# A change to a kernel

A Trainium2 kernel in raw Bass. Each change is traced through the code before it is run; then its result is given, and at the end why.

## The inputs

The reference program's inputs, by name, type and shape:

~~~text
x: float32 [625, 1024]
src: int32 [20625]
dst: int32 [20625]
edge_type_8: int32 [20625]
L0_gnn_weight: float32 [8, 1024, 1024]
L0_gnn_root: float32 [1024, 1024]
L0_gnn_bias: float32 [1024]
L0_gnn_w_gate: float32 [2048, 1024]
L0_gnn_b_gate: float32 [1024]
L0_ffn_weight_int8: int8 [1024, 1024]
L0_ffn_weight_scale: float32 [1024, 1]
L0_ffn_bias: float32 [1024]
L1_gnn_W: float32 [1024, 1024]
L1_gnn_b: float32 [1024]
L1_ffn_router_w: float32 [1024, 8]
L1_ffn_w1: float32 [8, 1024, 256]
L1_ffn_b1: float32 [8, 256]
L1_ffn_w2: float32 [8, 256, 1024]
L1_ffn_b2: float32 [8, 1024]
L1_ffn_sw1: float32 [1024, 256]
L1_ffn_sb1: float32 [256]
L1_ffn_sw2: float32 [256, 1024]
L1_ffn_sb2: float32 [1024]
~~~

## The kernel

This version passes the check below. Parts that the changes do not touch are left out, as marked.

~~~python
from contextlib import ExitStack
import numpy as np
import concourse.bass as bass
from concourse import mybir
F32 = mybir.dt.float32
F32R = mybir.dt.float32r
BF16 = mybir.dt.bfloat16
I32 = mybir.dt.int32
I8 = mybir.dt.int8
ALU = mybir.AluOpType
ACT = mybir.ActivationFunctionType
AX = mybir.AxisListType.X
N, D, R, E = 625, 1024, 8, 20625
P, C = 125, 5
NPAD = 626
HV = ((0, 314), (314, 312))
RI = R * N
TILES = 165
TG = 5
TK = E // TILES
NG = TILES // TG
DUMMY = C * 128 * RI
ACCN = 128 * 25008
EARLIER = 1024.0
CAP = 196
HC = CAP // 2
# ... lines 27 to 32 left out
RT = 10
SW = 2048
NHE = 6
NB = 8
WINDOWS = (0, 4)
HALF = (slice(0, 512), slice(512, D))
# ... lines 39 to 41 left out
    def up(self, *events):
        self.n += self.step
        for ev in events:
            self.value_of[ev] = (self.sem, self.n)
        return self.sem, self.step
# ... lines 47 to 49 left out
    def wait_ge(self, sem, value):
        if self.had.get(id(sem), 0) < value:
            self.had[id(sem)] = value
            self.e.wait_ge(sem, value)
# ... lines 54 to 62 left out
class Banks:
# ... lines 64 to 66 left out
        self.turn, self.held, self.freed, self.of = 0, {}, [()] * NB, {}
    def take(self, name, *freed):
        while self.turn % NB in self.held.values():
            self.turn += 1
        b = self.turn % NB
        self.turn += 1
        self.held[name] = self.of[name] = b
        old = self.freed[b]
        self.freed[b] = freed or old
        return b, old
    def drop(self, *names):
        for name in names:
            del self.held[name]
def gnn_ffn_kernel(nc, x, src, dst, typ, w_root, w_rel, w_gate, w_gnn, w_e1, w_e2, w_s1, w_s2, w_int8,
# ... lines 81 to 83 left out
    eod = nc.dram_tensor("eo_scratch", (NS7 + 128, D), F32, kind="Internal").ap()
    keyd = nc.dram_tensor("key_scratch", (TILES, 128), F32, kind="Internal").ap()
# ... lines 86 to 89 left out
    with ExitStack() as ctx:
# ... lines 91 to 103 left out
        xTh = sb("xTh", [128, 8, NPAD], F32R)
        xTl = sb("xTl", [128, 8, NPAD], F32R)
        sb("holex", [128, 2 * C * D - 16 * NPAD], F32)
        Uw = sb("U", [128, C, D], F32)
# ... lines 108 to 110 left out
        EOs = sb("EOs", [HC, 3, D], F32, phx)
# ... lines 112 to 115 left out
        BAw = sb("BA", [128, D], F32)
        BBw = sb("BB", [128, D], F32)
        U, XL, BA, BB = Uw[0:P], XLw[0:P], BAw[0:P], BBw[0:P]
        ident = sb("ident", [128, 128], F32)
        identb = sb("identb", [128, 128], BF16)
        onesf = sb("onesf", [128, 128], F32)
        ones2 = sb("ones2", [P, 2], F32R)
# ... lines 123 to 140 left out
        ps = ctx.enter_context(nc.psum_tensor("ps", [128, NB, 512], F32))
# ... lines 142 to 150 left out
        er = [sb(f"er{i}", [TK, TILES], I32, ph0) for i in range(3)]
        kr = sb("kr", [TK, TILES], F32, ph0)
        kc = sb("kc", [128, TILES], F32, ph0)
        krT = sb("krT", [128, 2, 128], F32, ph0)
# ... lines 155 to 161 left out
        Z = sb("Z", [128, ACCN // 2048], F32, ph0)
        sb("hole0", [128, 1960], F32, ph0)
        Hp = sb("Hp", [128, NHE, 2, 512], F32R, ph0)
# ... lines 165 to 214 left out
        def count(name, step=1):
            counts.append(Count(ctx.enter_context(nc.semaphore(name)), value_of, step))
            return counts[-1]
        def at(*event):
            return value_of[event] if known else value_of.get(event, (None, 0))
        product = count("products_done")
        a_hi, v_lo, p_lo = count("act_high_parts"), count("dve_low_parts"), count("pool_low_parts")
        a_row, v_row, p_row = count("act_done"), count("dve_done"), count("pool_done")
        a_out, v_out = count("act_evicted"), count("dve_evicted")
        f_pe, f_dve = count("many_products"), count("many_dve")
# ... lines 225 to 230 stand in the diff
        d_kr = [count(f"key_rows{i}", 16) for i in range(4)]
        d_acc = count("adj_added", 16)
        d_he = [count(f"h_out{i}", 16) for i in range(NHE)]
        d_adj = [count(f"adj_in{i}", 16) for i in range(2)]
        d_h = [count(f"h_in{i}", 16) for i in range(RT)]
        d_xl = count("x_again", 16)
        d_fa, d_fh, d_gr = (count(f"{n}", 16) for n in ("many_adj", "many_h", "rest_in"))
        d_sm, d_b2, d_w8 = count("router_in", 16), count("b2_in", 16), count("int8_in", 16)
        d_lane = count("lanes_padded", 16)
# ... lines 240 to 245 stand in the diff
        groups, tiles, tile = [], [], {}
        def group(source, rows, *names):
            for t, name in enumerate(names):
                tile[name] = len(tiles)
                tiles.append((len(groups), t, rows))
            groups.append((source, rows, len(names)))
        for q in range(4):
            group(w_root[q], 128, *[("root", q // 2, q % 2 * 4 + t) for t in range(4)])
        for q in range(4 * R):
            group(w_rel[q], 128, *[("rel", q // 4, q % 4 // 2, q % 2 * 4 + t) for t in range(4)])
        for hf in range(2):
# ... lines 257 to 263 left out
        for hf in range(2):
# ... lines 265 to 277 left out
        unit_tile = lambda unit, hf, k: tile[("root", hf, k) if unit == 0 else ("rel", unit - 1, hf, k) if unit <= R else ("zx", hf, k)]
        G0, S1 = tile["gnn", 0, 0], tile["s1", 0]
        pool_lo = [*range(G0 + 2, G0 + 10)]
        def places(i):
            g, t, rows = tiles[i]
            return stage[0:rows, g % 2, t * 512:(t + 1) * 512], rh[0:rows, i % RT, :], rl[0:rows, i % RT, :]
        def high_parts(e, on, to, split):
            for i in range(split[0], min(to, len(tiles))):
                if tiles[i][0] is None:
                    continue
                s, h, _ = places(i)
                on.wait_ge(*at("loaded", tiles[i][0]))
# ... lines 290 to 307 left out
        x_stat = lambda k, c: (xTh[:, k, c * P:(c + 1) * P], xTl[:, k, c * P:(c + 1) * P])
# ... lines 309 to 312 left out
        adjacency = lambda r: accd[0:DUMMY, :].rearrange("(c p f) o -> p c (f o)", c=C, p=128)[:, :, r * N:(r + 1) * N]
        acr = [a[:].rearrange("p (c i) -> p c i", c=C) for a in acb]
        keep = [sm[:, 7, :], sm[:, 4, :]]
        whole, rest = whole_[:, 0:C, 0:N], rest_[:, 0:C, 0:N]
# ... lines 317 to 319 left out
        gathered = [Uw[:, i, :] for i in range(C)] + [G[:, i, :] for i in range(7, 10)] + [BAw[:], BBw[:]]
        own_order = [(0, 0), (1, 0), (0, 1), (1, 1), (2, 0), (2, 1), (3, 0), (3, 1), (4, 0), (4, 1)]
        xe_row = lambda n, j: (2 * (n % 2) + j, n * CAP + j * HC)
        own_tile = lambda j, hf: len(tiles) + 2 * j + hf
# ... lines 324 to 329 stand in the diff
                source, rows, n = groups[g]
                name = next(k for k, i in tile.items() if tiles[i][0] == g)
                if g >= 2:
                    for i in range(len(tiles)):
                        if tiles[i][0] == g - 2:
                            on.wait_ge(*at("hi", i))
                            on.wait_ge(*at("lo", i))
                if name[0] == "gate" and g <= tiles[tile["gate", 0, 4]][0]:
                    on.wait_ge(*at("zx copied", 1))
                if g in (tiles[tile["e1", 2, 0]][0], tiles[tile["e2", 0, 0, 0]][0]):
# ... lines 340 to 353 stand in the diff
            def adjacency_in(r):
                on.wait_ge(*at("added", TILES - 1))
# ... lines 356 to 360 left out
            def h_in(r, hf):
                for k in range(C):
                    i = tile["h", r, hf, k]
# ... lines 364 to 370 stand in the diff
                    e.dma_start(*zeros[g - 12]).then_inc(*d_slot.up(("slot zero",)))
            h_in(0, 0)
# ... lines 373 to 375 left out
            for r in range(1, R):
# ... lines 377 to 380 left out
                if r == 2:
                    on.wait_ge(*at("unit", R + 1, 1, C - 1))
# ... lines 383 to 397 left out
            load(first("gnn", 1, 0))
            load(first("gnn", 1, 4))
            on.wait_ge(*at("ffn scaled", C - 1, 1))
            e.dma_start(BAw[:], nbias.partition_broadcast(128)).then_inc(*d_ba.up(("nbias",)))
            for g in range(first("s1", 0), first("s1", 0) + 9):
                load(g)
# ... lines 404 to 418 stand in the diff
                    for rows in (slice(0, 112), slice(112, P)):
                        e.dma_start(out_v[rows, c, HALF[hf]], X[rows, c, HALF[hf]]).then_inc(*d_out.up(("out",)))
            on.wait_ge(*at("out"))
        def tensor(e, on):
            def turn(name, c, source, *ready):
                for q in range(2):
                    b, freed = banks.take((name, "turn", c, q), (name, "lo", c, q))
                    for ev in (*ready, *freed):
                        on.wait_ge(*at(*ev))
                    on.wait_ge(*at("ident"))
# ... lines 429 to 431 left out
                    ins.then_inc(*product.up((name, "turned", c, q)))
                    banks.drop((name, "turn", c, q))
            def three(b, i, stats, first, last):
                rows = tiles[i][2]
# ... lines 436 to 441 left out
            def by_tile(name, first, K, stat, freed, ready=(), also=None):
                took = [banks.take((*name, c), freed(c)) for c in range(C)]
                for k in range(K):
                    for c, (b, old) in enumerate(took):
                        on.wait_ge(*at("lo", first + k))
                        for ev in (*ready, *(old if k == 0 else ())):
                            on.wait_ge(*at(*ev))
                        ins = three(b, first + k, stat(k, c), k == 0, k == K - 1)
                        if k == K - 1:
                            ins.then_inc(*product.up((*name, c), *([("used", first + k)] if c == C - 1 else [])))
                        elif c == C - 1:
                            ins.then_inc(*product.up(("used", first + k)))
                    if also:
                        also(k)
                banks.drop(*[(*name, c) for c in range(C)])
            def by_chunk(name, first, K, stat, freed, ready, between, middle):
                took = [banks.take((*name, c), freed(c)) for c in range(C)]
                for c, (b, old) in enumerate(took):
                    for k in range(K):
                        on.wait_ge(*at("lo", first + k))
                        for ev in (*ready(c), *(old if k == 0 else ())):
                            on.wait_ge(*at(*ev))
                        ins = three(b, first + k, stat(k, c), k == 0, k == K - 1)
                        if k == K - 1:
                            ins.then_inc(*product.up((*name, c), *([("used", first + k)] if c == C - 1 else [])))
                        elif c == C - 1:
                            ins.then_inc(*product.up(("used", first + k)))
                        if k == K // 2:
                            middle(c)
                    between(c)
# ... lines 472 to 485 stand in the diff
                    freed = lambda c, unit=unit, hf=hf: ("u" if unit == 0 else "he", unit, c, hf) if unit else ("u", 0, c, hf)
                    first = unit_tile(unit, hf, 0)
                    if unit == 0 and hf == 0:
                        by_chunk(("unit", 0, 0), first, 8, x_stat, freed, lambda c: (("n1", "lo", c, 1),), nothing,
# ... lines 490 to 496 stand in the diff
                b, freed = banks.take(("counts", r), ("numbers", r))
                on.wait_ge(*at("sources summed", r))
                on.wait_ge(*at("ones2"))
                for ev in freed:
                    on.wait_ge(*at(*ev))
                for c in range(C):
                    ins = e.matmul(ps[0:P, b, 2 * c:2 * c + 2], Sr[:, r % 2, c * P:(c + 1) * P], ones2[:], start=True, stop=True)
                ins.then_inc(*product.up(("counts", r)))
                banks.drop(("counts", r))
            def most_turned(k):
                if k == 3:
# ... lines 508 to 511 left out
                    e.transpose(ps[0:1, b, 0:P], qs[:, 4:5], ident[0:P, 0:P]).then_inc(*product.up(("most turned",)))
# ... lines 513 to 531 left out
            by_chunk(("gate", 0), tile["gate", 0, 0], 8, u_stat, lambda c: ("z", 0, c), lambda c: (("un", "lo", c, 1),),
                     lambda c: u_turn(C - 1) if c == 0 else None, nothing)
            end_chunks(("gate", 0))
            by_chunk(("gate", 1), tile["gate", 1, 0], 8, u_stat, lambda c: ("z", 1, c), lambda c: (), nothing, nothing)
# ... lines 536 to 643 left out
            def expert_turn(n):
                for j in range(2):
                    q, _ = xe_row(n, j)
# ... lines 647 to 765 left out
        def many_products(e, on, freed):
            for ev in [*many_starts, *freed]:
                on.wait_ge(*at(*ev))
            for r in range(R):
# ... lines 770 to 781 left out
                for hf in range(2):
                    for way in (5, 6):
                        edges = acb[1][0:P, :] if way == 5 else Ar[:, 0, :, :].rearrange("p c i -> p (c i)").bitcast(F32)
# ... lines 785 to 812 left out
        def scalar(e, on):
            split = [0]
            highs = lambda to: high_parts(e, on, to, split)
            def root(name, c):
                on.wait_ge(*at(name, "mv", c))
                on.wait_ge(*at("eps"))
                e.activation(sm[:, 0, c:c + 1], mv[:, c, 1:2], ACT.Sqrt, bias=epst[:, 0:1]).then_inc(*a_row.up((name, "root", c)))
            def norm(name, c, *ready):
                on.wait_ge(*at(name, "shift", c))
                for ev in ready:
                    on.wait_ge(*at(*ev))
                e.activation(U[:, c, :], X[:, c, :], ACT.Identity, bias=sm[:, 2, c:c + 1], scale=sm[:, 3, c:c + 1]).then_inc(*a_row.up((name, "norm", c)))
            def turned(name, c, th, *over):
                for q in range(2):
                    b = banks.of[name, "turn", c, q]
                    on.wait_ge(*at(name, "turned", c, q))
                    for ev in over:
# ... lines 830 to 840 stand in the diff
                    on.wait_ge(*at("equal", g - 4))
                e.dma_start(KR[:, g % 4, :], keyflat[g * TG * 128:(g + 1) * TG * 128].partition_broadcast(128)).then_inc(*d_kr[g % 4].up(("kr", g)))
            def adjacency_copy(r):
# ... lines 844 to 848 left out
                    on.wait_ge(*at("zx copied", 0))
                if r >= 2:
# ... lines 851 to 886 stand in the diff
                    if unit and unit <= R:
                        for c in range(C):
                            on.wait_ge(*at("unit", unit, hf, c))
                            if s + c >= NHE:
                                on.wait_ge(*at("he slot", s + c - NHE))
                            on.wait_ge(*at("rows below"))
                            e.copy(Hp[0:P, (s + c) % NHE, 0, :], ps[0:P, banks.of["unit", unit, hf, c], :]).then_inc(*a_out.up(("he high", unit, c, hf)))
                        for c in range(C):
                            on.wait_ge(*at("he", unit, c, hf))
                            e.dma_start(h_part(unit - 1, hf, c), Hp[:, s % NHE, :, :].bitcast(F32).rearrange("p a n -> p (a n)")).then_inc(
# ... lines 897 to 899 left out
            for hf in range(2):
                for c in range(C):
                    on.wait_ge(*at("he", R + 1, c, hf))
                    on.wait_ge(*at("unit", R + 1, 1, C - 1))
                    e.copy(ZX[:, c, HALF[hf]], zx_place(c, hf)).then_inc(*a_row.up(("zx copied", hf)))
# ... lines 905 to 912 left out
            highs(tile["gate", 0, 5])
# ... lines 914 to 916 left out
            highs(tile["gate", 0, 0] + RT)
# ... lines 918 to 920 left out
            for c in range(C):
                on.wait_ge(*at("un", "turned", c, 1))
                e.activation(U[:, c, :], U[:, c, :], ACT.Tanh).then_inc(*a_row.up(("tanh", c)))
            for c in range(C):
                on.wait_ge(*at("spread", R - 1, 1, C - 1))
                on.wait_ge(*at("xn", c))
                e.activation(X[:, c, :], XL[:, c, :], ACT.Identity, bias=mv[:, c, 0:1], scale=keep[1][:, c:c + 1]).then_inc(*a_row.up(("x plus xn", c)))
            highs(tile["gate", 1, 0] + RT)
            on.wait_ge(*at("degree"))
            e.activation(deg[:, 1, :], deg[:, 0, :], ACT.Sqrt).then_inc(*a_row.up(("degree root",)))
            for c in range(C):
                root("n2", c)
# ... lines 933 to 935 left out
            for k in range(1, 8):
                on.wait_ge(*at("w8"))
                on.wait_ge(*at("gate", 1, C - 1))
                e.copy(Wb[:, k, :], w8(k)).then_inc(*a_row.up(("wb", k)))
            for c in (1, 3, 4):
# ... lines 941 to 947 stand in the diff
                    turned("n3", c - 2, xTh)
                on.wait_ge(*at("adj turned", c))
                for n, (i, j) in enumerate(swaps(c)):
                    e.copy(part_of(AT, j, i), ps[0:P, banks.of["adj turn", c, n // 4], n % 4 * P:n % 4 * P + P]).then_inc(*a_out.up(("at", c)))
                root("n3", c)
                if c < C - 1:
                    norm("n3", c)
            def g_high(c, hf):
                on.wait_ge(*at("g", c, hf))
                on.wait_ge(*at("inverse root"))
                on.wait_ge(*at("ffn", C - 1, 1))
                e.activation(gh[:, c, HALF[hf]], U[:, c, HALF[hf]], ACT.Copy, scale=deg[:, 3, c:c + 1]).then_inc(*a_row.up(("g high", c, hf)))
# ... lines 960 to 999 left out
            def routed_out(n):
                for t in range(4):
                    highs(tile["e2", n, t // 2, t % 2] + RT)
                if n == 7:
                    for hf in range(2):
                        for j in range(2):
# ... lines 1006 to 1008 left out
                            e.copy(rh[0:HC, i % RT, :], ps[0:HC, banks.of["out", 7, j, hf], :]).then_inc(*a_out.up(("own high", j, hf)))
                    return
                for j in range(2):
                    m = 2 * n + j
                    for hf in range(2):
# ... lines 1014 to 1016 left out
                        if m >= 3:
                            on.wait_ge(*at("eo out", (m - 3) // 2, (m - 3) % 2))
                        e.copy(EOs[:, m % 3, HALF[hf]], ps[0:HC, banks.of["out", n, j, hf], :]).then_inc(*a_out.up(("eo", n, j, hf)))
            logits(0)
            turned("n4", C - 2, xTh)
            turned("n4", C - 1, xTh)
            logits(1)
            on.wait_ge(*at("b2"))
            e.copy(b2s[:], EOs[0:K2, 0, :]).then_inc(*a_row.up(("b2 high",)))
            on.wait_ge(*at("centred"))
            e.activation(ga[2][:], ga[1][:], ACT.Exp).then_inc(*a_row.up(("exp",)))
# ... lines 1028 to 1036 stand in the diff
            for n in range(6):
                routed_in(n + 1)
                slots(n + 2)
                if n == 4:
# ... lines 1041 to 1043 left out
                    for j in range(2):
                        e.copy(S7[:, j, 0:4 * P], ps[0:HC, banks.of["s7", j], 0:4 * P]).then_inc(*a_out.up(("S7", j)))
                    e.copy(S7[:, :, 4 * P:N], ps[0:HC, banks.of["s7", 2], 0:2 * P].rearrange("p (j n) -> p j n", j=2)).then_inc(*a_out.up(("S7", 2)))
# ... lines 1047 to 1050 left out
        def vector(e, on):
            split = [0]
            lows = lambda to: low_parts(e, on, to, split, v_lo)
# ... lines 1054 to 1078 left out
            def turned(name, c, th, tl):
                for q in range(2):
                    b = banks.of[name, "turn", c, q]
                    h, l = (t[:, 4 * q:4 * q + 4, c * P:(c + 1) * P] for t in (th, tl))
                    on.wait_ge(*at(name, "hi", c, q))
                    e.tensor_tensor(l, ps[:, b, 0:4 * P].rearrange("p (k n) -> p k n", k=4), h.bitcast(F32), ALU.subtract).then_inc(
                        *v_out.up((name, "lo", c, q)))
            def n1(c):
                stats("n1", c, 0, U, ("x", c))
                stats("n1", c, 1, U)
                begin("n1", c)
                finish("n1", c, U, False)
            def key_window(g):
                cols = slice(g * TG, (g + 1) * TG)
                on.wait_ge(*at("kr", g))
                on.wait_ge(*at("key columns"))
                on.wait_ge(*at("later"))
                if g:
                    on.wait_ge(*at("cnt", g - 1))
                for j in range(TG):
                    t, j0 = g * TG + j, (TG - 1 - j) * 128
                    e.scalar_tensor_tensor(out=EQ[:, j, :], in0=KR[:, g % 4, :], scalar=kc[:, t:t + 1], in1=later[:, j0:j0 + TG * 128],
                                           op0=ALU.is_equal, op1=ALU.mult).then_inc(*v_row.up(("equal", g)))
                on.wait_ge(*at("equal", g))
                e.tensor_reduce(cnt[:, cols], EQ[:], AX, ALU.add).then_inc(*v_row.up(("cnt", g)))
                on.wait_ge(*at("kd"))
                on.wait_ge(*at("cnt", g))
                e.scalar_tensor_tensor(out=kd1[:, cols], in0=cnt[:, cols], scalar=EARLIER, in1=kd1[:, cols], op0=ALU.is_lt, op1=ALU.mult).then_inc(
                    *v_row.up(("kd first", g)))
                on.wait_ge(*at("kd first", g))
                e.tensor_tensor(idx[:, cols], kd1[:, cols], dum[:], ALU.add).then_inc(*v_row.up(("idx", g)))
# ... lines 1110 to 1118 stand in the diff
            e.tensor_scalar(k, er[0][:], float(P), None, ALU.is_ge).then_inc(*v_row.up(("chunk of source", 1)))
            for c in range(2, C):
                on.wait_ge(*at("chunk of source", c - 1))
                e.scalar_tensor_tensor(out=k, in0=er[0][:], scalar=float(c * P), in1=k, op0=ALU.is_ge, op1=ALU.add).then_inc(
                    *v_row.up(("chunk of source", c)))
            on.wait_ge(*at("chunk of source", C - 1))
            e.scalar_tensor_tensor(out=kr[:], in0=k, scalar=float(128 - P), in1=er[0][:], op0=ALU.mult, op1=ALU.add).then_inc(*v_row.up(("key row",)))
            on.wait_ge(*at("key row"))
            e.scalar_tensor_tensor(out=kr[:], in0=kr[:], scalar=float(RI), in1=er[1][:], op0=ALU.mult, op1=ALU.add).then_inc(
                *v_row.up(("key place",)))
            on.wait_ge(*at("key place"))
            e.scalar_tensor_tensor(out=k, in0=er[2][:], scalar=float(N), in1=kr[:], op0=ALU.mult, op1=ALU.add).then_inc(
                *v_row.up(("key columns",)))
            on.wait_ge(*at("key columns"))
# ... lines 1133 to 1168 stand in the diff
                                *v_out.up(("he", unit, c, hf)))
                            s += 1
                        else:
                            on.wait_ge(*at("unit", unit, hf, c))
# ... lines 1173 to 1175 left out
                            e.tensor_tensor(zx_place(c, hf), ps[0:P, b, :], BB[:, HALF[hf]], ALU.add).then_inc(*v_out.up(("he", unit, c, hf)))
            def sources_summed(r):
                on.wait_ge(*at("adj", r))
                on.wait_ge(*at("added", TILES - 1))
# ... lines 1180 to 1240 left out
            lows(tile["gate", 0, 5])
# ... lines 1242 to 1249 left out
            lows(tile["gate", 0, 0] + RT)
# ... lines 1251 to 1260 left out
                e.tensor_tensor(ZX[:, c, HALF[0]], ps[0:P, banks.of["gate", 0, c], :], ZX[:, c, HALF[0]], ALU.add).then_inc(*v_out.up(("z", 0, c)))
# ... lines 1262 to 1264 left out
            lows(tile["gate", 1, 0] + RT)
# ... lines 1266 to 1275 left out
                e.tensor_tensor(U[:, c, HALF[1]], ps[0:P, banks.of["gate", 1, c], :], U[:, c, HALF[1]], ALU.mult).then_inc(*v_out.up(("z", 1, c)))
                on.wait_ge(*at("z", 1, c))
                on.wait_ge(*at("x plus z", c))
                e.tensor_tensor(X[:, c, HALF[1]], X[:, c, HALF[1]], U[:, c, HALF[1]], ALU.add).then_inc(*v_row.up(("x1", c, 1)))
# ... lines 1280 to 1475 left out
            on.wait_ge(*at("comb"))
            e.tensor_copy(combh[:], comb[:, :, 0:9]).then_inc(*v_row.up(("comb high",)))
# ... lines 1478 to 1483 stand in the diff
                for cc in range(C):
                    on.wait_ge(*at("x plus fbias", cc))
                e.tensor_scalar(BB[:, c * CAP:(c + 1) * CAP], BA[:, 0:CAP], p7[:, c:c + 1], None, ALU.is_equal).then_inc(*v_row.up(("T7",)))
            for hf in range(2):
                for c in range(C):
# ... lines 1489 to 1491 left out
                    e.scalar_tensor_tensor(out=X[:, c, HALF[hf]], in0=ps[0:P, banks.of["shared", hf, c], :], scalar=0.1, in1=X[:, c, HALF[hf]],
                                           op0=ALU.mult, op1=ALU.add).then_inc(*v_out.up(("y shared", c, hf)))
            def second_biases(hf, chunks):
                for c in chunks:
                    on.wait_ge(*at("b2", c, hf))
                    on.wait_ge(*at("y shared", c, hf))
                    e.tensor_tensor(X[:, c, HALF[hf]], X[:, c, HALF[hf]], ps[0:P, banks.of["b2", c, hf], :], ALU.add).then_inc(*v_out.up(("y b2", c, hf)))
            def slots(n):
                for j in range(2):
                    for k4 in range(2):
                        ks, cols = slice(4 * k4, 4 * k4 + 4), slice(j * HC, (j + 1) * HC)
                        on.wait_ge(*at("xeh", n, j, k4))
                        e.tensor_tensor(xel[:, n % 2, ks, cols], ps[:, banks.of["slots", n, j, k4], 0:4 * HC].rearrange("p (k n) -> p k n", k=4),
                                        xeh[:, n % 2, ks, cols].bitcast(F32), ALU.subtract).then_inc(*v_out.up(("xel", n, j, k4)))
# ... lines 1506 to 1509 left out
            def routed_out(n):
                for t in range(4):
                    lows(tile["e2", n, t // 2, t % 2] + RT)
            def combine(c, k):
# ... lines 1514 to 1517 left out
                if k:
                    on.wait_ge(*at("y back", c, 0))
# ... lines 1520 to 1525 stand in the diff
            for n in range(6):
                routed_in(n + 1)
# ... lines 1528 to 1535 left out
            for hf in range(2):
                combine(hf, 1 - hf)
                for j in range(2):
                    i = own_tile(j, hf)
                    on.wait_ge(*at("own high", j, hf))
                    e.tensor_tensor(rl[0:HC, i % RT, :], ps[0:HC, banks.of["out", 7, j, hf], :], rh[0:HC, i % RT, :].bitcast(F32), ALU.subtract).then_inc(
# ... lines 1542 to 1598 left out
        def pool(e, on):
            split = [0]
            lows = lambda to: low_parts(e, on, to, split, p_lo)
            loose = dict(allow_small_or_imprecise_dtypes=True)
            e.memset(onesf[:], 1.0).then_inc(*p_row.up(("ones",)))
            on.wait_ge(*at("ones"))
            e.affine_select(out=ident[:], in_=onesf[:], pattern=[[-1, 128]], compare_op=ALU.is_equal, fill=0.0, base=0,
                            channel_multiplier=1).then_inc(*p_row.up(("ident",)))
            e.memset(Z[:], 0.0).then_inc(*p_row.up(("Z",)))
            e.memset(later[:], 1.0).then_inc(*p_row.up(("later ones",)))
            on.wait_ge(*at("later ones"))
# ... lines 1610 to 1612 left out
            e.affine_select(out=triu[:], in_=onesf[:], pattern=[[1, 128]], compare_op=ALU.is_gt, fill=0.0, base=0,
                            channel_multiplier=-1).then_inc(*p_row.up(("triu",)))
            e.iota(wt8[:], pattern=[[-1, 8]], base=8, channel_multiplier=0, **loose).then_inc(*p_row.up(("wt8",)))
            e.iota(dms7[:], pattern=[[0, 1]], base=NS7, channel_multiplier=1, **loose).then_inc(*p_row.up())
# ... lines 1617 to 1622 stand in the diff
            for n in range(TILES):
                on.wait_ge(*at("idx", n // TG))
# ... lines 1625 to 1630 left out
            for c in range(C):
                on.wait_ge(*at("total", R - 1))
                e.tensor_tensor(part_of(Atot, c, c), part_of(Atot, c, c), ident[0:P, 0:P], ALU.add).then_inc(*p_row.up(("self loops",)))
# ... lines 1634 to 1636 left out
            for c in range(C):
                on.wait_ge(*at("gap", c))
                on.wait_ge(*at("zx copied", 1))
                e.tensor_tensor(ZX[:, c, HALF[1]], ZX[:, c, HALF[1]], U[:, c, HALF[1]], ALU.mult).then_inc(*p_row.up(("zx gap", c)))
# ... lines 1641 to 1646 left out
                e.tensor_tensor(X[:, c, HALF[0]], X[:, c, HALF[0]], U[:, c, HALF[0]], ALU.add).then_inc(*p_row.up(("x1", c, 0)))
# ... lines 1648 to 1671 left out
            e.iota(BA[:, 0:CAP], pattern=[[1, CAP]], base=NS7, channel_multiplier=0, **loose).then_inc(*p_row.up(("slot numbers",)))
            for c in range(C):
                for k in range(2):
# ... lines 1675 to 1678 left out
                    e.indirect_dma_start(xed, bass.IndirectOffsetOnAxis(ap=SI[:, k, c:c + 1], axis=0), Uw[:, c, :], None).then_inc(*d_sc.up(("filled",)))
            def slots_in(n):
                for j in range(2):
                    q, row = xe_row(n, j)
                    on.wait_ge(*at("filled"))
                    if n >= 2:
                        on.wait_ge(*at("slots turned", n - 2, j, 1))
# ... lines 1686 to 1691 stand in the diff
                    on.wait_ge(*at("eo out", n, j))
                for ev in (("slots turned", 6, 1, 1), ("slots turned", 7, 1, 1), ("in", 8, 1, 1, 3), ("T7 turned",), ("SI7",), ("slot zero",)):
                    on.wait_ge(*at(*ev))
                e.indirect_dma_start(g, None, eod, bass.IndirectOffsetOnAxis(ap=SI7[:, k, c:c + 1], axis=0)).then_inc(*d_g[i].up(("back", i)))
# ... lines 1696 to 1735 left out
        def _(eng):
            tensor(eng, Waiter(eng))
        @block.sync
        def _(eng):
            sync(eng, Waiter(eng))
        @block.gpsimd
        def _(eng):
            pool(eng, Waiter(eng))
        @block.scalar
        def _(eng):
            scalar(eng, Waiter(eng))
        @block.vector
        def _(eng):
# ... lines 1749 to 1759 left out
    def up(w):
        return w.reshape(-1, 8, 128, 256).transpose(0, 2, 1, 3).reshape(-1, 128, 2048)
# ... lines 1762 to 1765 left out
    for row in (0, 32, 64):
# ... lines 1767 to 1792 left out
~~~

## The check

Each version is built for the chip and then run in the instruction-level simulator with its race detector on. The run must end, and the outputs must be finite and agree with the reference within bounds. A version can fail by a data race, a semaphore race, a deadlock, NaN or inf, wrong values, a read of memory that it has not written, or a refusal by the build. The simulator fills memory that was never written with NaN and refuses most reads of bytes that still belong to an earlier tile.

## Change 1, to the kernel above

~~~diff
--- before.py
+++ after.py
@@ -225,6 +225,7 @@
         g_pe, g_dve = count("rest_products"), count("rest_dve")
         d_group = [count(f"weights{i}", 16) for i in range(2)]
         d_x = [count(f"x_in{c}", 16) for c in range(C)]
+        d_below = count("rows_below", 16)
         d_edge, d_key = count("edges_in", 16), count("keys_out", 16)
         d_ba, d_bb = count("row_a_in", 16), count("row_b_in", 16)
         d_zero, d_slot = count("adj_zeroed", 16), count("slots_zeroed", 16)
@@ -240,6 +241,7 @@
         d_sc = count("slots_filled", 16)
         d_xe = [count(f"slots_in{i}", 16) for i in range(4)]
         d_eo = [count(f"expert_out{i}", 16) for i in range(3)]
+        d_last = [count(f"last_out{i}", 16) for i in range(2)]
         d_g = [count(f"expert_back{i}", 16) for i in range(2 * C)]
         d_out = count("out_stored", 16)
         banks = Banks()
@@ -324,6 +326,12 @@
         def x_rows(e, to, c, landed, event):
             for r0, r1 in ((0, 128),) if c < C - 1 else ((0, 112), (112, P)):
                 e.dma_start(to[r0:r1, c, :], x[c * P + r0:c * P + r1, :]).then_inc(*landed.up(*([event] if r1 >= P else [])))
+        def expert_store(e, on, n):
+            for j in range(2):
+                s, (_, row) = (2 * n + j) % 3, xe_row(n, j)
+                for hf in range(2):
+                    on.wait_ge(*at("eo", n, j, hf))
+                e.dma_start(eod[row:row + HC, :], EOs[:, s, :]).then_inc(*(d_last[j] if n == 6 else d_eo[s]).up(("eo out", n, j)))
         h_last = [("h_out", R - 1, hf, c) for hf in range(2) for c in range(C)]
         def sync(e, on):
             def load(g):
@@ -340,14 +348,17 @@
                     on.wait_ge(*at("slots_in", 0, 1))
                 e.dma_start(stage[0:rows, g % 2, 0:n * 512], source).then_inc(*d_group[g % 2].up(("loaded", g)))
             first = lambda *name: tiles[tile[name]][0]
-            for i, a in enumerate((src, dst, typ)):
-                e.dma_start(er[i][:], a.rearrange("(p t) -> p t", p=TK)).then_inc(*d_edge.up(("edges",)))
             x_rows(e, Uw, 0, d_x[0], ("x", 0))
             load(0)
-            x_rows(e, Uw, 2, d_x[2], ("x", 2))
-            x_rows(e, Uw, 4, d_x[4], ("x", 4))
+            x_rows(e, Uw, 1, d_x[1], ("x", 1))
             load(1)
+            for c in range(2, C):
+                x_rows(e, Uw, c, d_x[c], ("x", c))
             e.dma_start(BAw[:], rbias.partition_broadcast(128)).then_inc(*d_ba.up(("rbias",)))
+            load(2)
+            on.wait_ge(*at("Z"))
+            for s in range(NHE):
+                e.dma_start(Hp[P:128, s, :, :].bitcast(F32).rearrange("p a n -> p (a n)"), Z[0:128 - P, 0:D]).then_inc(*d_below.up(("rows below",)))
             e.dma_start(BBw[:], gbias.partition_broadcast(128)).then_inc(*d_bb.up(("gbias",)))
             on.wait_ge(*at("Z"))
             e.dma_start(Uw[P:128, C - 1, :], Z[0:128 - P, 0:D]).then_inc(*d_lane.up(("lanes of none",)))
@@ -364,7 +375,7 @@
                     on.wait_ge(*at("h_out", r, hf, k))
                     on.wait_ge(*at("used", i - RT))
                     e.dma_start(ring[:, i % RT, :, :].bitcast(F32).rearrange("p a n -> p (a n)"), h_part(r, hf, k)).then_inc(*d_h[i % RT].up(("lo", i)))
-            for g in range(2, first("gate", 0, 0)):
+            for g in range(3, first("gate", 0, 0)):
                 load(g)
                 if 12 <= g < 12 + len(zeros):
                     on.wait_ge(*at("Z"))
@@ -404,15 +415,9 @@
                 if g == first("s1", 0) + 1:
                     on.wait_ge(*at("gnn end"))
                     e.dma_start(EOs[0:K2, 0, :], b2).then_inc(*d_b2.up(("b2",)))
-            for n in range(7):
-                for j in range(2):
-                    s, (_, row) = (2 * n + j) % 3, xe_row(n, j)
-                    for hf in range(2):
-                        on.wait_ge(*at("eo", n, j, hf))
-                    e.dma_start(eod[row:row + HC, :], EOs[:, s, :]).then_inc(*d_eo[s].up(("eo out", n, j)))
-                for g in range(first("s1", 0) + 9 + 2 * n, first("s1", 0) + 11 + 2 * n):
-                    if g < len(groups):
-                        load(g)
+            for g in range(first("s1", 0) + 9, len(groups)):
+                load(g)
+            expert_store(e, on, 6)
             for c in range(C):
                 for hf in range(2):
                     on.wait_ge(*at("y own", c, hf))
@@ -472,14 +477,16 @@
             def end_chunks(name):
                 banks.drop(*[(*name, c) for c in range(C)])
             nothing = lambda c: None
-            b, freed = banks.take(("keys",), ("key rows",))
-            on.wait_ge(*at("key columns"))
-            on.wait_ge(*at("ident"))
-            for ev in freed:
-                on.wait_ge(*at(*ev))
-            e.transpose(ps[:, b, 0:128], kc[:, 0:128], ident[:]).then_inc(*product.up())
-            e.transpose(ps[0:TILES - 128, b, 128:256], kc[:, 128:TILES], ident[:]).then_inc(*product.up(("keys turned",)))
-            banks.drop(("keys",))
+            def keys_turned(k):
+                if k == 1:
+                    b, freed = banks.take(("keys",), ("key rows",))
+                    on.wait_ge(*at("key columns"))
+                    on.wait_ge(*at("ident"))
+                    for ev in freed:
+                        on.wait_ge(*at(*ev))
+                    e.transpose(ps[:, b, 0:128], kc[:, 0:128], ident[:]).then_inc(*product.up())
+                    e.transpose(ps[0:TILES - 128, b, 128:256], kc[:, 128:TILES], ident[:]).then_inc(*product.up(("keys turned",)))
+                    banks.drop(("keys",))
             turn("n1", 0, U, ("n1", "norm", 0))
             for unit in range(R + 2):
                 for hf in range(2):
@@ -490,7 +497,7 @@
                                  lambda c: turn("n1", c + 1, U, ("n1", "norm", c + 1)) if c + 1 < C else None)
                         end_chunks(("unit", 0, 0))
                     else:
-                        by_tile(("unit", unit, hf), first, 8, x_stat, freed)
+                        by_tile(("unit", unit, hf), first, 8, x_stat, freed, (), None if unit else keys_turned)
             u_turn = lambda c: turn("un", c, U, ("u", R, c, 0), ("u", R, c, 1))
             a_stat = lambda r: lambda k, c: (Ar[:, r % 2, k, c * P:(c + 1) * P], None)
             def counts(r):
@@ -830,11 +837,11 @@
                         on.wait_ge(*at(*ev))
                     e.copy(th[:, 4 * q:4 * q + 4, c * P:(c + 1) * P], ps[:, b, 0:4 * P].rearrange("p (k n) -> p k n", k=4)).then_inc(
                         *a_out.up((name, "hi", c, q)))
-            def pads(name, *ready):
+            def pads(name, how, *ready):
                 for t in (xTh, xTl):
                     for ev in ready:
                         on.wait_ge(*at(*ev))
-                    e.activation(t[:, :, N:NPAD], onesf[:, 0:8].unsqueeze(2), ACT.Copy, scale=0.0).then_inc(*a_row.up((name,)))
+                    e.activation(t[:, :, N:NPAD], onesf[:, 0:8].unsqueeze(2), how, scale=0.0).then_inc(*a_row.up((name,)))
             def key_rows(g):
                 on.wait_ge(*at("keys out"))
                 if g >= 4:
@@ -851,36 +858,38 @@
                     on.wait_ge(*at("spread", r - 2, 1, C - 1))
                     on.wait_ge(*at("sources summed", r - 2))
                 e.copy(Ar[:, r % 2, :, :].rearrange("p c i -> p (c i)"), acb[r % 2][0:P, :]).then_inc(*a_row.up(("adj", r)))
-            for c in (1, 3):
-                x_rows(e, Uw, c, d_x[c], ("x", c))
-            pads("pad", ("ones",))
-            b = banks.of["keys",]
-            on.wait_ge(*at("keys turned"))
-            e.copy(krT[:, 0, :], ps[:, b, 0:128]).then_inc(*a_out.up())
-            e.copy(krT[0:TILES - 128, 1, :], ps[0:TILES - 128, b, 128:256]).then_inc(*a_out.up(("key rows",)))
-            on.wait_ge(*at("key rows"))
-            e.dma_start(keyd[0:128, :], krT[:, 0, :]).then_inc(*d_key.up())
-            e.dma_start(keyd[128:TILES, :], krT[0:TILES - 128, 1, :]).then_inc(*d_key.up(("keys out",)))
+            for i, a in enumerate((src, dst, typ)):
+                e.dma_start(er[i][:], a.rearrange("(p t) -> p t", p=TK)).then_inc(*d_edge.up(("edges",)))
+            pads("pad", ACT.Sqrt, ("ones",))
             root("n1", 0)
+            highs(4)
             turned("n1", 0, xTh, ("pad",))
-            highs(4)
-            for g in range(4):
-                key_rows(g)
             root("n1", 1)
             highs(8)
-            root("n1", 2)
             for c in range(C):
                 if c + 1 < C:
                     turned("n1", c + 1, xTh)
-                if c + 3 < C:
-                    root("n1", c + 3)
-            g, s = 1, 0
+                if c + 2 < C:
+                    root("n1", c + 2)
+                if c == 2:
+                    highs(RT)
+            g, s = 0, 0
             for unit in range(R + 2):
                 for hf in range(2):
                     if unit or hf:
                         for k in range(8):
                             highs(unit_tile(unit, hf, k) + RT)
-                            if k in WINDOWS and g < NG:
+                            if unit == 0 and k == 2:
+                                b = banks.of["keys",]
+                                on.wait_ge(*at("keys turned"))
+                                e.copy(krT[:, 0, :], ps[:, b, 0:128]).then_inc(*a_out.up())
+                                e.copy(krT[0:TILES - 128, 1, :], ps[0:TILES - 128, b, 128:256]).then_inc(*a_out.up(("key rows",)))
+                                on.wait_ge(*at("key rows"))
+                                e.dma_start(keyd[0:128, :], krT[:, 0, :]).then_inc(*d_key.up())
+                                e.dma_start(keyd[128:TILES, :], krT[0:TILES - 128, 1, :]).then_inc(*d_key.up(("keys out",)))
+                            if unit == 0 and 4 <= k < 7:
+                                key_rows(k - 4)
+                            if unit and k in WINDOWS and g < NG:
                                 if g + 3 < NG:
                                     key_rows(g + 3)
                                 g += 1
@@ -941,7 +950,7 @@
                 on.wait_ge(*at("q inverse"))
                 on.wait_ge(*at("row max", c))
                 e.activation(U[:, c, :], U[:, c, :], ACT.Identity, bias=magt[:, 0:1], scale=qs[:, 3:4]).then_inc(*a_row.up(("q magic", c)))
-            pads("pad again", ("x1", C - 1, 0), ("x1", C - 1, 1))
+            pads("pad again", ACT.Copy, ("x1", C - 1, 0), ("x1", C - 1, 1))
             for c in range(C):
                 highs(G0 + 2 + 2 * min(c + 1, 4))
                 if c > 1:
@@ -1028,9 +1037,11 @@
             highs(S1 + RT)
             silu(8, 0, hsm, ("gnn end",))
             silu(8, 1, hsm, ("gnn end",))
+            highs(S1 + RT + 4)
             on.wait_ge(*at("comb turned"))
             e.copy(cT[:, 0:4 * P], ps[0:K2, banks.of["comb", 0], 0:4 * P]).then_inc(*a_out.up(("cT half", 0)))
             e.copy(cT[:, 4 * P:N], ps[0:K2, banks.of["comb", 1], 0:P]).then_inc(*a_out.up(("cT half", 1), ("cT",)))
+            highs(S1 + RT + 6)
             slots(0)
             slots(1)
             routed_in(0)
@@ -1110,9 +1121,26 @@
             e.memset(epst[:], EPS).then_inc(*v_row.up())
             e.memset(magt[:], MAGIC).then_inc(*v_row.up(("eps",)))
             e.memset(kc[96:128, :], float(DUMMY + TG * 128)).then_inc(*v_row.up(("keys of none",)))
-            e.memset(Hp[96:128, :, :, :].bitcast(F32), 0.0).then_inc(*v_row.up(("rows below",)))
-            on.wait_ge(*at("ones"))
-            e.tensor_copy(ones2[:], onesf[0:P, 0:2]).then_inc(*v_row.up(("ones2",)))
+            def root_out(hf, c):
+                on.wait_ge(*at("unit", 0, hf, c))
+                on.wait_ge(*at("rbias"))
+                on.wait_ge(*at("n1", "turned", c, 1))
+                e.tensor_tensor(U[:, c, HALF[hf]], ps[0:P, banks.of["unit", 0, hf, c], :], BA[:, HALF[hf]], ALU.add).then_inc(*v_out.up(("u", 0, c, hf)))
+            n1(0)
+            lows(2)
+            turned("n1", 0, xTh, xTl)
+            lows(4)
+            n1(1)
+            lows(8)
+            for c in range(C):
+                if c + 1 < C:
+                    turned("n1", c + 1, xTh, xTl)
+                if c + 2 < C:
+                    n1(c + 2)
+                if c == 2:
+                    lows(RT)
+                if c:
+                    root_out(0, c - 1)
             on.wait_ge(*at("edges"))
             on.wait_ge(*at("keys of none"))
             k = kc[0:TK, :]
@@ -1133,36 +1161,25 @@
             on.wait_ge(*at("dum"))
             e.tensor_tensor(kd1[:].rearrange("p (g t) -> p g t", t=TG), kc[:].rearrange("p (g t) -> p g t", t=TG),
                             dum[:].unsqueeze(1).broadcast_to([128, NG, TG]), ALU.subtract).then_inc(*v_row.up(("kd",)))
-            n1(0)
-            turned("n1", 0, xTh, xTl)
-            lows(4)
-            n1(1)
-            lows(8)
-            n1(2)
-            for c in range(C):
-                if c + 1 < C:
-                    turned("n1", c + 1, xTh, xTl)
-                if c + 3 < C:
-                    n1(c + 3)
+            root_out(0, C - 1)
             on.wait_ge(*at("ident"))
             e.tensor_copy(identb[:], ident[:]).then_inc(*v_row.up(("identb",)))
-            key_window(0)
-            g, s = 1, 0
+            on.wait_ge(*at("ones"))
+            e.tensor_copy(ones2[:], onesf[0:P, 0:2]).then_inc(*v_row.up(("ones2",)))
+            g, s = 0, 0
             for unit in range(R + 2):
                 for hf in range(2):
                     if unit or hf:
                         for k in range(8):
                             lows(unit_tile(unit, hf, k) + RT)
-                            if k in WINDOWS and g < NG:
+                            if unit and k in WINDOWS and g < NG:
                                 key_window(g)
                                 g += 1
                     for c in range(C):
                         b = banks.of["unit", unit, hf, c]
                         if unit == 0:
-                            on.wait_ge(*at("unit", 0, hf, c))
-                            on.wait_ge(*at("rbias"))
-                            on.wait_ge(*at("n1", "turned", C - 1, 1))
-                            e.tensor_tensor(U[:, c, HALF[hf]], ps[0:P, b, :], BA[:, HALF[hf]], ALU.add).then_inc(*v_out.up(("u", 0, c, hf)))
+                            if hf:
+                                root_out(1, c)
                         elif unit <= R:
                             on.wait_ge(*at("he high", unit, c, hf))
                             e.tensor_tensor(Hp[0:P, s % NHE, 1, :], ps[0:P, b, :], Hp[0:P, s % NHE, 0, :].bitcast(F32), ALU.subtract).then_inc(
@@ -1478,6 +1495,7 @@
             e.tensor_copy(comb[:, :, 32:41], comb[:, :, 0:9]).then_inc(*v_row.up())
             on.wait_ge(*at("comb high"))
             e.tensor_tensor(comb[:, :, 64:K2], comb[:, :, 0:9], combh[:].bitcast(F32), ALU.subtract).then_inc(*v_row.up(("comb low",)))
+            lows(S1 + RT + 4)
             for c in range(C):
                 on.wait_ge(*at("p7"))
                 on.wait_ge(*at("slot numbers"))
@@ -1520,6 +1538,7 @@
                 e.scalar_tensor_tensor(out=X[:, c, :], in0=gathered[2 * c + k][0:P], scalar=gs[:, 5 + k, c:c + 1], in1=X[:, c, :],
                                        op0=ALU.mult, op1=ALU.add).then_inc(*v_row.up(("y back", c, k)))
             second_biases(0, range(C))
+            lows(S1 + RT + 6)
             slots(0)
             slots(1)
             routed_in(0)
@@ -1617,6 +1636,7 @@
             e.iota(dms[:], pattern=[[128, 2 * C]], base=NS, channel_multiplier=1, **loose).then_inc(*p_row.up(("dms",)))
             for c in range(C):
                 on.wait_ge(*at("x", c))
+            on.wait_ge(*at("loaded", 1))
             for place in adj_zeros:
                 on.wait_ge(*at("Z"))
                 e.dma_start(place, Z[:]).then_inc(*d_zero.up(("adj zero",)))
@@ -1686,6 +1706,10 @@
                     e.dma_start(U[0:HC, q, :], xed[row:row + HC, :]).then_inc(*d_xe[q].up(("slots_in", n, j)))
             for n in range(8):
                 slots_in(n)
+                if n > 3:
+                    expert_store(e, on, n - 4)
+            expert_store(e, on, 4)
+            expert_store(e, on, 5)
             for i, g in enumerate(gathered):
                 c, k = divmod(i, 2)
                 for n, j in ((5, 1), (6, 0), (6, 1)):
~~~

### Trace

1. Hunks in order.
 - New counts `d_below` and `d_last[0..1]`.
 - `expert_store` is factored out. It uses `EOs` slots, `eod` rows, and `d_eo[s]` or `d_last[j]`.
 - Sync: edge loads leave, all x chunks are loaded here, `load(2)` moves up, and six DMAs zero `Hp[P:128]`. The load loop starts at 3, the late loads lose their interleaved stores, and `expert_store(6)` ends them.
 - Tensor: the key transposes move into unit 0, half 1, at k == 1.
 - Scalar: edge loads arrive, `pads` takes a function (Sqrt first), the n1 order changes, the key copies move, and windows start at unit 1. Two `highs` calls are added.
 - Vector: the `Hp` memset is removed, `root_out` is added, n1 comes before the key arithmetic, windows start at unit 1, and two `lows` calls are added.
 - Pool: waits for `("loaded", 1)` and issues stores 0..5.

2. Is the new `Hp` zeroing complete and awaited? The slots are s = 0..5, each `Hp[125:128, s]` with 1024 floats, fed by `Z[0:3, 0:1024]`. Z is 128*25008/2048 = 1563 wide. The event is rewritten six times, so its value is 96, the full sum. Scalar waits `at("rows below")` before its first copy into Hp, and that same queue later issues the stores of `Hp[:, s % NHE]`. Rows 96..124, which the old memset also covered, are written by `e.copy` (high) and the subtract (low) before each store. No unwritten byte is sent.

3. Can sync stick at `load(2)`? It needs hi and lo of tiles 0..3. Scalar runs pads, `root("n1", 0)`, `highs(4)`. Vector runs n1(0), `lows(2)`, turned 0, `lows(4)`. n1(0) needs x 0 and scalar's root, while root needs mv and eps, both set earlier on vector. Turned 0 needs scalar's copy, which follows `highs(4)` and does not depend on lows. Group 0 is loaded before that wait. x 1..4 and rbias are issued before `load(2)` as well. This closes.

4. First-layer loop by hand.
 - Banks: n1 0 takes 0 and 1; unit (0,0) takes 2..6. Turn 1 takes 7 and 0, turn 2 takes 1 and 7, turn 3 takes 0 and 1, turn 4 takes 7 and 0. Each old release is an earlier n1 `lo` event, already passed on vector.
 - Vector c=0: turned 1, n1(2).
 - Vector c=2: turned 3, n1(4), `lows(10)`, `root_out(0, 1)`. Scalar does turned 3, root 4, `highs(10)`, in matching order.
 - Product (0,0,c-1) needs turn c inside its middle, which needs norm c, and n1(c) is already done.
 - Last trip, c=4: `root_out(0, 3)`. The last one follows the key arithmetic.
 No cycle appears.

5. `root_out` now overwrites `U[:, c]` while later chunks are still being normalised. Its wait is `at("n1", "turned", c, 1)`. The transpose of q=1 follows q=0 on TensorE, and the Trainium skill's TensorE page says matmuls complete in program order, so both reads of that chunk are over. Other n1 work touches other chunks. The rbias wait is kept.

6. Do the moved key transposes get a safe bank? Unit (0,1) takes turns 25..29, banks 1..5. `("keys",)` takes bank 6, whose release is `("u", 0, 4, 0)`, the `root_out(0, C - 1)` call. Vector reaches it after the key columns, which need only edges and pad keys. Tensor waits at k=1 after `used` of tile 9. Vector's `lows(18)` needs used 0..7, given by chunk 4 of half 0. Scalar at k=2 runs `highs(20)`, needing used 9, already given, then waits for `keys turned`. `by_tile`'s sixth and seventh arguments are `()` and the callback, as defined. `banks.of["keys",]` is filled by the tensor trace before use.

7. Window count: NG = 165/5 = 33. Units 1..9 give 9*2*2 = 36 turns, so window 32 falls in unit 9, half 0, k 0. Key rows 0..2 are fetched at k = 4, 5, 6. Row 3 comes at g=0, row 4 at g=1 waiting `equal 0`, and row 32 at g=29. Vector window g needs kr g, issued before the first window for rows 0..2 and three turns ahead from row 3 on. Pool's adds await idx, and `adjacency_in` awaits the last add. That sits after the weight loads for unit 9, so there is no cycle.

8. `pads` with Sqrt: scale 0.0 on ones gives sqrt(0) = 0 in `[128, 8, 1]`. Other calls in the kernel use Sqrt, Exp and Tanh on this engine, Exp and Tanh without an explicit bias. The output is the same F32R tile as with Copy. The value is unchanged.

9. Stores on pool. m = 2n+j. Does the three-slot ring lock against `slots_in`? Store n is issued after `slots_in(n + 4)`, which needs slots turned n+2. Scalar's visible order is `routed_in(n+1)`, `slots(n+2)`; the call of `routed_out(n)` is in omitted lines, presumably after. Eo 3 (n=1) needs store 0, preceded by turned 2. Eo 5 (n=2) needs store 1, preceded by turned 3. `slots(7)`, at n=5, needs `slots_in(7)`, behind store 2 only. Stores 4 and 5 follow with no further inputs ahead of them. No lock is found.

10. The gather waits for (5,1), (6,0), (6,1), but (6,j) now lives on `d_last`, so `d_eo[0]` up to m=9 and `d_eo[1]` up to m=10 have no direct wait. Is this a race on `eod`? Before writing EOs for m=12, scalar waits `at("eo out", (m - 3) // 2, (m - 3) % 2)`, which is m=9; for m=13 it is m=10. Store 12 waits `("eo", 6, 0, hf)`, and the gather waits for store 12. So 9 and 10 are complete by a chain, each earlier member of their counts too, and m=11 is awaited directly. Moreover no `d_eo` count is shared by two stores in flight.

11. Sync now runs every load before `expert_store(6)`. The loads still wait hi and lo of g-2. Eo 12 and 13 need only pool's stores 9 and 10, and n=7 writes `rh`, not EOs. No cycle.

12. The added `highs`/`lows`: two late groups per expert fit four e1 tiles and four e2 tiles. S1+14 then needs used S1..S1+3, over once both silu(8) inputs exist. S1+16 needs S1+4 and S1+5, used by the shared product that vector already awaits. The load of expert 0's second group may wait for `slots_in 0 1`. The visible vector lines after `comb low` hold no slot-index work, so that scatter seems not to depend on what follows. Some of these bodies are omitted, so this rests on partial sight.

13. Pool's wait for `loaded 1` is met by an unconditional early load. The edge loads keep one count at 48, with a single final wait. Semaphores total about 79, under the 256 on the core, of which some are reserved.

14. Weighing: no printed line yields a fault. The riskiest new access is the gather of `eod` with stores split over two queues and new counts, closed by scalar's `eo out` wait at m-3. The remaining doubt is a lock through the early `highs`/`lows` around the shared expert. The forecast is a pass.

Verdict before the run: it passes the check (chance of passing: 82 in 100).

### Result

The version passed the check.

## Why change 1 passed

A near version deadlocked:

~~~text
DeadlockException: Deadlock detected!
simulate(): machine quiescent with 38 timeline(s) still parked — deadlock:
  core 0 I-10947: parked on SemWait { wait: SyncWait { sync_type: semaphore, id: 163, ant_name: Some("expert_out0"), wait_mode: sem_ge_imm, wait_value: Some(32), wait_reg: None }, receive_overhead_ns: 8 }
  core 0 I-13665: parked on SemWait { wait: SyncWait { sync_type: semaphore, id: 101, ant_name: Some("act_high_parts"), wait_mode: sem_ge_imm, wait_value: Some(230), wait_reg: None }, receive_overhead_ns: 7 }
[cut]
~~~

From that version to this one:

~~~diff
--- before.py
+++ after.py
@@ -242,4 +242,5 @@
         d_xe = [count(f"slots_in{i}", 16) for i in range(4)]
         d_eo = [count(f"expert_out{i}", 16) for i in range(3)]
+        d_last = [count(f"last_out{i}", 16) for i in range(2)]
         d_g = [count(f"expert_back{i}", 16) for i in range(2 * C)]
         d_out = count("out_stored", 16)
@@ -331,5 +332,5 @@
                 for hf in range(2):
                     on.wait_ge(*at("eo", n, j, hf))
-                e.dma_start(eod[row:row + HC, :], EOs[:, s, :]).then_inc(*d_eo[s].up(("eo out", n, j)))
+                e.dma_start(eod[row:row + HC, :], EOs[:, s, :]).then_inc(*(d_last[j] if n == 6 else d_eo[s]).up(("eo out", n, j)))
         h_last = [("h_out", R - 1, hf, c) for hf in range(2) for c in range(C)]
         def sync(e, on):
~~~

The fragile place is the numbering of the store counts. `up` adds to `self.n` when the code is traced and records that value for the event. The printed blocks trace `sync` before `gpsimd`.

Stores 0 to 5 are now traced in `pool`, while `expert_store(e, on, 6)` is traced in `sync`. The near version put all of them on `d_eo[s]`. Slot 0 therefore numbered m=12 as 16, m=0 as 32 and m=3 as 48.

At run time m=0 is the first store and raises the semaphore only to 16. For m=3, `scalar` waits for m=0 through `on.wait_ge(*at("eo out", (m - 3) // 2, (m - 3) % 2))`, that is for 32. Every other increment of that count (m=3, 6, 9 and 12) lies behind that wait. The message shows exactly `expert_out0` parked at 32. That this is scalar's wait for m=3, and that the `act_high_parts` wait at 230 follows from it, is likely, since the message names no source line.

`(d_last[j] if n == 6 else d_eo[s])` leaves each `d_eo` count to one queue, traced in the order it executes. m=0 then has value 16, and m=12 and m=13 have their own counts. The rule comes from the code. In the kernel before the change, all fourteen stores (n = 0 to 6, two each) stood in one `sync` loop, so both orders agreed.

On a chip. No chip run of this version is shown, and a pass in the simulator leaves that open.

The trace in hindsight. The forecast was right, but no step found the main risk. Step 10 came nearest: it closed the gather through scalar's m-3 wait, which is sound, yet it treated `d_last` as a loss of coverage. It never computed what value `up` assigns when sync is traced before pool. Step 9 looked for a lock and followed only dependencies between events.

Step 9 is false in "behind store 2 only": `slots_in(7)` follows stores 0, 1 and 2 on the pool queue. Step 1 undercounts: the diff also adds `highs(RT)` on scalar, and `lows(2)` and `lows(RT)` on vector, beside the two late calls on each.

Step 9 guessed at the place of `routed_out` ("presumably after"), and step 12 rested on omitted bodies. The pass settles both doubts, about a lock in the store ring and in the early `highs`/`lows`, for the simulator.

To carry over. When stores sharing a traced count are split over two queues, write out the value each event receives in trace order and compare it with the order in which the increments can happen at run time.
